# A change to a kernel

A Trainium2 kernel in Tile. Each change is traced through the code before it is run; then its result is given, and at the end why.

## The inputs

From the reference program:

~~~python
kernel_name = 'mk_gnn_ffn_d4_gnn_r32_0f6aa9'
~~~

The reference program's inputs, by name, type and shape:

~~~text
x: float32 [3125, 256]
src: int32 [53125]
dst: int32 [53125]
edge_attr_64: float32 [53125, 64]
edge_type_8: int32 [53125]
L0_gnn_g0: float32 [256]
L0_gnn_b0: float32 [256]
L0_gnn_W1a: float32 [256, 256]
L0_gnn_b1a: float32 [256]
L0_gnn_g1: float32 [256]
L0_gnn_bt1: float32 [256]
L0_gnn_W1b: float32 [256, 256]
L0_gnn_b1b: float32 [256]
L0_gnn_W2a: float32 [256, 256]
L0_gnn_b2a: float32 [256]
L0_gnn_g2: float32 [256]
L0_gnn_bt2: float32 [256]
L0_gnn_W2b: float32 [256, 256]
L0_gnn_b2b: float32 [256]
L0_ffn_W_fx: float32 [256, 512]
L0_ffn_b_fx: float32 [512]
L0_ffn_W_x: float32 [256, 512]
L0_ffn_b_x: float32 [512]
L0_ffn_W_slice: float32 [64, 64]
L0_ffn_b_slice: float32 [64]
L0_ffn_W_q: float32 [64, 64]
L0_ffn_W_k: float32 [64, 64]
L0_ffn_W_v: float32 [64, 64]
L0_ffn_W_out: float32 [512, 256]
L0_ffn_b_out: float32 [256]
L0_ffn_temperature: float32 [1, 8, 1, 1]
L1_gnn_W: float32 [256, 256]
L1_gnn_att_src: float32 [4, 64]
L1_gnn_att_dst: float32 [4, 64]
L1_gnn_bias: float32 [256]
L1_gnn_lin_w: float32 [256, 256]
L1_gnn_lin_b: float32 [256]
L1_ffn_Wr: float32 [256, 8]
L1_ffn_br: float32 [8]
L1_ffn_ln_g: float32 [8, 256]
L1_ffn_ln_b: float32 [8, 256]
L1_ffn_W1: float32 [8, 256, 1024]
L1_ffn_b1: float32 [8, 1024]
L1_ffn_W2: float32 [8, 1024, 256]
L1_ffn_b2: float32 [8, 256]
L2_gnn_W1: float32 [256, 576]
L2_gnn_b1: float32 [256]
L2_gnn_W2: float32 [256, 256]
L2_gnn_b2: float32 [256]
L2_gnn_W_ih: float32 [768, 256]
L2_gnn_b_ih: float32 [768]
L2_gnn_W_hh: float32 [768, 256]
L2_gnn_b_hh: float32 [768]
L2_ffn_router_w: float32 [32, 256]
L2_ffn_router_b: float32 [32]
L2_ffn_W1: float32 [32, 256, 64]
L2_ffn_b1: float32 [32, 64]
L2_ffn_W2: float32 [32, 64, 256]
L2_ffn_b2: float32 [32, 256]
L3_gnn_basis: float32 [4, 256, 256]
L3_gnn_w_comp: float32 [8, 4]
L3_gnn_bias: float32 [256]
L3_ffn_router_w1: float32 [256, 128]
L3_ffn_router_b1: float32 [128]
L3_ffn_router_w2: float32 [128, 6]
L3_ffn_router_b2: float32 [6]
L3_ffn_expert_w1: float32 [6, 256, 256]
L3_ffn_expert_b1: float32 [6, 256]
L3_ffn_expert_w2: float32 [6, 256, 256]
L3_ffn_expert_b2: float32 [6, 256]
L3_ffn_expert_w3: float32 [6, 256, 256]
L3_ffn_expert_b3: float32 [6, 256]
~~~

## The kernel

This version passes the check below. Parts that the changes do not touch are left out, as marked.

~~~python
from contextlib import ExitStack
import concourse.bass as bass
import concourse.tile as tile
from concourse import mybir
from concourse.masks import make_identity
from concourse._compat import with_exitstack
F32 = mybir.dt.float32
F32R = mybir.dt.float32r
BF16 = mybir.dt.bfloat16
I32 = mybir.dt.int32
U32 = mybir.dt.uint32
AF = mybir.ActivationFunctionType
# ... lines 13 to 19 left out
P = 128
NT = 25
NP = NT * P
# ... lines 23 to 36 left out
def graph_kernel(ctx: ExitStack, tc: tile.TileContext, a: dict, out: bass.AP):
# ... lines 38 to 94 left out
    before = const.tile([P, P], F32, name="before", tag="before")
# ... lines 96 to 249 left out
    RE = 68
# ... lines 251 to 255 left out
    etab = table("edges", NS_ * P, RE)
# ... lines 257 to 266 left out
    def empty_slots(z, j0, j1):
        for j in range(j0, j1):
            i = nc.sync.dma_start(etab[j * SL * P:(j + 1) * SL * P, :].rearrange("(p b r) w -> p b (r w)", p=P, b=2),
                                  z[:, None, :].to_broadcast([P, 2, SL // 2 * RE]))
# ... lines 271 to 422 left out
    def record(pool, h):
        rec = pool.tile([P, EH, RE], F32, name="rec", tag="rec")
        c, t = h // 2, h % 2 * EH
        nc.sync.dma_start(rec[:, :, 4:RE], a["attr_run"].rearrange("(c p t) f -> c p t f", c=EC, p=P)[c, :, t:t + EH])
# ... lines 427 to 503 left out
            ns = slice(t * P, (t + n) * P)
            for m in range(KC):
                nc.scalar.activation(xT[:, m, ns], xT[:, m, ns], AF.Identity, bias=sc[:, m, 1:2], scale=sc[:, m, 0:1])
            hs = halves(work, [P, KC, 512], "h0")
            split(hs[0][:, :, :n * P], hs[1][:, :, :n * P], xT[:, :, ns])
            node_product(psum, u, t, n, hs, w1)
    def node_product(psum, u, t, n, hs, w):
        for j in range(n):
            js = slice(j * P, (j + 1) * P)
            po = psum.tile([P, D], F32, name="po", tag="po")
            chained(po, three([lambda c, h=h: h[:, c, js] for h in hs], [lambda c, w_=w_: w_[:, c, :] for w_ in w]))
            split(u[0][:, t + j, :], u[1][:, t + j, :], po)
    def one_hots(work, e, n):
        o = work.tile([P, 2, n, P], BF16, name="oab", tag=f"oab{n}", bufs=3)
        nc.vector.tensor_tensor(o, lane_b[:, None, None, :].to_broadcast([P, 2, n, P]),
                                e.rearrange("p n k -> p k n").unsqueeze(3).to_broadcast([P, 2, n, P]), ALU.is_equal)
        return o
    def count_block(work, psum, g, i, A):
        t, n = GRP[g]
        pa = psum.tile([P, 512], F32, name="pa", tag="pa")
        v = ends.rearrange("p (j i) k -> p j i k", i=SL)
        o = one_hots(work, v[:, t:t + n, i, 0:2], n)
        for j in range(n):
            pairs = [(o[:, 0, j, :], o[:, 1, j, :])]
            if i == t + j:
                r = one_hots(work, v[:, t + j, NT:SL, 0:2], 1)
                pairs += [(ident_b, ident_b), (r[:, 0, 0, :], r[:, 1, 0, :])]
            chained(pa[:, j * P:(j + 1) * P], pairs)
        nc.scalar.copy(A, pa[:, :n * P])
    def aggregate(psum, g, u, block, zT, bias, st):
        t, n = GRP[g]
        pz = [psum.tile([P, 512], F32, name=f"pz{m}", tag=f"pz{m}") for m in range(KC)]
        for i in range(NT):
            A = block(i)
            for m in range(KC):
                for k in range(2):
                    nc.tensor.matmul(pz[m][:, :n * P], lhsT=u[k][:, i, m * P:(m + 1) * P], rhs=A,
                                     start=(i == 0 and k == 0), stop=(i == NT - 1 and k == 1))
        for m in range(KC):
            nc.scalar.activation(zT[:, m, t * P:(t + n) * P], pz[m][:, :n * P], AF.Identity, bias=bias[:, m:m + 1])
            node_stats(st, m, g, zT)
    def gin_hidden(pool, work, zT, st, gam, bet):
        sc = pool.tile([P, KC, 2], F32, name="zc", tag="zc")
        for m in range(KC):
            nc.vector.tensor_copy(sc[:, m, :], batch_scale(st[:, m], gam[:, m:m + 1], bet[:, m:m + 1]))
        def group(t, n):
            ns = slice(t * P, (t + n) * P)
            for m in range(KC):
                nc.scalar.activation(zT[:, m, ns], zT[:, m, ns], AF.Relu, bias=sc[:, m, 1:2], scale=sc[:, m, 0:1])
            hs = halves(work, [P, KC, 512], "hz")
            split(hs[0][:, :, :n * P], hs[1][:, :, :n * P], zT[:, :, ns])
            return hs
        return group
    def gin_fast(s2, rpool):
        with tc.tile_pool(name="ginz", bufs=1) as zpool:
            zT = zpool.tile([P, KC, NP], F32, name="zT", tag="zT")
            st = zpool.tile([P, KC, 7, 6], F32, name="zst", tag="zst")
            u = halves(zpool, [P, NT, D], "u")
            five = {}
            with tc.tile_pool(name="gk", bufs=1) as keep:
                with tc.tile_pool(name="ends0", bufs=1) as pool:
                    state, *more = edge_ends(keep, pool)
                with tc.tile_pool(name="sortp", bufs=2, space=PSUM) as psum, tc.tile_pool(name="gi", bufs=1) as pool, \
                        tc.tile_pool(name="gsw", bufs=1) as swork, \
                        tc.tile_pool(name="giw", bufs=1) as iwork:
                    v = gin_vectors(zpool)
                    w1 = split_weight(pool, pool, a["L0_gnn_W1a"], "w1a")
                    z = keep.tile([P, SL // 2 * RE], F32, name="z", tag="z")
                    nc.gpsimd.memset(z, -1.0)
                    empty_slots(z, 0, 5)
                    recs = [record(rpool, h) for h in range(2)]
                    empty_slots(z, 5, 8)
                    chunk = sort_edges(swork, psum, state, *more)
                    empty_source = empty_sources(keep.tile([P, QT, RE], F32, name="zs", tag="zs"))
                    for c in range(EC):
                        chunk(c)
                        if c == 0:
                            gin_input(pool, iwork, psum, v, u, w1, zT)
                        for h in (2 * c, 2 * c + 1):
                            if h + 2 < 2 * EC:
# ... lines 584 to 591 stand in the diff
                                load_ends(g)
                    window_starts(swork, psum, state)
                    nc.vector.tensor_reduce(doubt[:, 0:1], state["bad"], AX.X, ALU.max)
                with tc.tile_pool(name="gap", bufs=2, space=PSUM) as psum, tc.tile_pool(name="gw", bufs=2) as work:
                    def counted(g, i):
                        t, n = GRP[g]
                        if i % 5 == 0:
                            five[0] = work.tile([P, 5, 512], F32R, name="A5", tag="A5", bufs=3)
                        A = five[0][:, i % 5, :n * P]
                        count_block(work, psum, g, i, A)
                        if i % 5 == 4:
                            nc.scalar.dma_start(acnt[i - 4:i + 1, :, t * P:(t + n) * P].rearrange("i p d -> p i d"),
                                                five[0][:, :, :n * P].bitcast(F32))
                        return A
                    for g in range(7):
                        aggregate(psum, g, u, lambda i: counted(g, i), zT, v["b1a"], st)
                with tc.tile_pool(name="erp", bufs=2, space=PSUM) as psum, tc.tile_pool(name="erw", bufs=2) as work:
                    end_rows(psum, work)
                    window_targets()
            with tc.tile_pool(name="gm", bufs=1) as pool, tc.tile_pool(name="gmw", bufs=2) as work, \
                    tc.tile_pool(name="gmp", bufs=2, space=PSUM) as psum:
                w1b, w2a = (split_weight(pool, pool, a[f"L0_gnn_W{k}"], f"w{k}") for k in ("1b", "2a"))
                hidden = gin_hidden(pool, work, zT, st, v["g1"], v["bt1"])
                for t, n in GRP:
                    hs = hidden(t, n)
                    h1 = work.tile([P, KC, 512], F32, name="h1", tag="h1")
                    for m in range(KC):
                        ms = slice(m * P, (m + 1) * P)
                        ph = psum.tile([P, 512], F32, name="ph", tag="ph")
                        chained(ph[:, :n * P], three([lambda c, w_=w_: w_[:, c, ms] for w_ in w1b],
                                                     [lambda c, h=h: h[:, c, :n * P] for h in hs]))
                        nc.scalar.activation(h1[:, m, :n * P], ph[:, :n * P], AF.Relu, bias=v["b1b"][:, m:m + 1])
                    h1s = halves(work, [P, KC, 512], "h1s")
                    split(h1s[0][:, :, :n * P], h1s[1][:, :, :n * P], h1[:, :, :n * P])
                    node_product(psum, u, t, n, h1s, w2a)
            with tc.tile_pool(name="g2w", bufs=2) as work, tc.tile_pool(name="g2p", bufs=2, space=PSUM) as psum, \
                    tc.tile_pool(name="s2w", bufs=1) as swork, tc.tile_pool(name="s2p", bufs=1, space=PSUM) as spsum:
                source_ends(s2, swork)
                chunk = sort_sources(s2, swork, spsum)
                send = send_sources(rpool, s2)
                def stored(g, i):
                    t, n = GRP[g]
                    if i % 5 == 0:
                        five[0] = work.tile([P, 5, 512], F32R, name="A5", tag="A5", bufs=3)
                        nc.sync.dma_start(five[0][:, :, :n * P].bitcast(F32),
                                          acnt[i:i + 5, :, t * P:(t + n) * P].rearrange("i p d -> p i d"))
                    return five[0][:, i % 5, :n * P]
                chunk(0)
                for g in range(7):
                    send()
                    chunk(g + 1)
                    aggregate(psum, g, u, lambda i: stored(g, i), zT, v["b2a"], st)
                send()
            with tc.tile_pool(name="gn", bufs=1) as pool, tc.tile_pool(name="gnw", bufs=2) as work, \
                    tc.tile_pool(name="gnp", bufs=4, space=PSUM) as psum:
                w2b = split_weight(pool, pool, a["L0_gnn_W2b"], "w2b")
                b2b = split_row(pool, pool, a["L0_gnn_b2b"], "b2b")
                hidden = gin_hidden(pool, work, zT, st, v["g2"], v["bt2"])
                for t, n in GRP:
                    hs = hidden(t, n)
                    for j in range(n):
                        js = slice(j * P, (j + 1) * P)
                        po = psum.tile([P, D], F32, name="po", tag="po")
                        chained(po, three([lambda c, h=h: h[:, c, js] for h in hs],
                                          [lambda c, w_=w_: w_[:, c, :] for w_ in w2b]) + [(ones2, b2b)])
                        add_relu(t + j, po)
    NQ, QT = 2 * NT, 10
    qtab = table("by_source", NQ * QT * P, RE)
    def empty_sources(z):
        nc.gpsimd.memset(z, 0.0)
# ... lines 662 to 669 stand in the diff
            nc.sync.dma_start(si[:, k, :].rearrange("p (c t) -> p c t", c=EC),
                              a[f"{s}_run"][0:EP].rearrange("(c p t) -> p c t", c=EC, p=P))
        hi = work.tile([P, ET], I32, name="hi2", tag="hi2")
        nc.vector.tensor_single_scalar(hi, si[:, 0, :], 6, op=ALU.arith_shift_right)
        nc.vector.tensor_copy(s2["half"], hi)
        nc.vector.tensor_single_scalar(hi, si[:, 0, :], 63, op=ALU.bitwise_and)
        nc.vector.tensor_copy(s2["place"], hi)
        nc.vector.tensor_copy(s2["to"], si[:, 1, :])
    def sort_sources(s2, work, psum):
        K = NQ
        total = work.tile([P, K], F32, name="tot2", tag="tot2")
        nc.vector.memset(total, 0.0)
        over = work.tile([P, ECT], F32, name="over2", tag="over2")
        nc.vector.memset(over, 0.0)
        def chunk(c):
            cs = slice(c * ECT, (c + 1) * ECT)
            oh = work.tile([P, ECT, K], BF16, name="oh", tag="oh")
            nc.vector.tensor_tensor(oh, iota[:, None, :K].to_broadcast([P, ECT, K]),
                                    s2["half"][:, cs].unsqueeze(2).to_broadcast([P, ECT, K]), ALU.is_equal)
            run, part = running(work, oh, K)
            cnt = work.tile([P, K], F32, name="cnt2", tag="cnt2")
            nc.vector.tensor_copy(cnt, part[:, 4, :])
            ps = psum.tile([P, 512], F32, name="pfx2", tag="pfx2")
            chained(ps[:, :K], [(upper, cnt), (ones, total)])
            nc.vector.tensor_tensor(total, total, cnt, ALU.add)
            bi = work.tile([P, 2, K], I32, name="bi", tag="bi")
            nc.vector.tensor_copy(bi[:, 0, :], ps[:, :K])
            nc.vector.tensor_single_scalar(bi[:, 1, :], bi[:, 0, :], 4, op=ALU.arith_shift_right)
            nc.vector.tensor_single_scalar(bi[:, 0, :], bi[:, 0, :], 15, op=ALU.bitwise_and)
            bb = work.tile([P, 2, K], BF16, name="bb", tag="bb")
            nc.vector.tensor_copy(bb, bi)
            nc.vector.tensor_tensor(part[:, 0:4, :], part[:, 0:4, :], bb[:, 0:1, :].to_broadcast([P, 4, K]), ALU.add)
            nc.vector.tensor_tensor(run, run, part[:, 0:4, :].unsqueeze(2).to_broadcast([P, 4, ECT // 4, K]), ALU.add)
            nc.vector.tensor_tensor(run, run, oh.rearrange("p (b t) k -> p b t k", b=4), ALU.mult)
            rk = work.tile([P, 2, ECT], F32, name="rk2", tag="rk2")
            nc.vector.tensor_reduce(rk[:, 0, :], run.rearrange("p b t k -> p (b t) k"), AX.X, ALU.add)
            nc.vector.tensor_tensor(oh, oh, bb[:, 1:2, :].to_broadcast([P, ECT, K]), ALU.mult)
            nc.vector.tensor_reduce(rk[:, 1, :], oh, AX.X, ALU.add)
            nc.vector.scalar_tensor_tensor(rk[:, 0, :], rk[:, 1, :], 16.0, rk[:, 0, :], op0=ALU.mult, op1=ALU.add)
            nc.vector.tensor_single_scalar(rk[:, 1, :], rk[:, 0, :], float(QT * P), op=ALU.is_ge)
            nc.vector.tensor_tensor(over, over, rk[:, 1, :], ALU.max)
            nc.vector.scalar_tensor_tensor(rk[:, 0, :], s2["half"][:, cs], float(QT * P), rk[:, 0, :],
                                           op0=ALU.mult, op1=ALU.add)
            nc.vector.scalar_tensor_tensor(rk[:, 0, :], rk[:, 1, :], float(FAR), rk[:, 0, :], op0=ALU.mult, op1=ALU.add)
            nc.vector.tensor_copy(s2["row"][:, cs], rk[:, 0, :])
            if c == EC - 1:
                nc.vector.tensor_reduce(doubt[:, 1:2], over, AX.X, ALU.max)
        return chunk
    def send_sources(pool, s2):
        n = 2 * EC
        recs = [record(pool, h) for h in range(2)]
        done = iter(range(n))
        def send():
            for h in (next(done), next(done)):
                if h + 2 < n:
                    recs.append(record(pool, h + 2))
                hs = slice(h * EH, (h + 1) * EH)
                rec = recs[h]
                nc.gpsimd.memset(rec[:, :, 2:4], 0.0)
                nc.gpsimd.tensor_copy(rec[:, :, 0:1], s2["place"][:, hs].unsqueeze(2))
                nc.gpsimd.tensor_copy(rec[:, :, 1:2].bitcast(I32), s2["to"][:, hs].unsqueeze(2))
                for t in range(EH):
                    apart(put_rows(qtab, s2["row"][:, h * EH + t:h * EH + t + 1], rec[:, t, :], NQ * QT * P), qtab)
        return send
    def msg_fast():
        ptab = dram.tile([2, NP, D], F32, name="msg_p", tag="msg_p")
        qrow = table("msg_q", NP, D)
        rtab = table("msg_r", NP, D + 2)
        with tc.tile_pool(name="msg", bufs=1) as keep:
            hmv = keep.tile([P, NT, 2], F32, name="hmv", tag="hmv")
            xs = halves(keep, [P, KC, NP], "mx")
            with tc.tile_pool(name="msgx", bufs=1) as xp, tc.tile_pool(name="msgw", bufs=2) as work, \
                    tc.tile_pool(name="msgp", bufs=2, space=PSUM) as psum:
                w1 = [split_weight(xp, work, a["L2_gnn_W1T"][k * D:(k + 1) * D, :], f"mw{k}") for k in range(2)]
                b1 = split_row(xp, xp, a["L2_gnn_b1"], "mb1")
                mv = ln_stats(X, NT)
                nc.vector.tensor_copy(hmv, mv)
                for t, n in GRP:
                    xl = work.tile([P, 4, D], F32, name="xl", tag="xl")
                    for j in range(n):
# ... lines 750 to 767 left out
            with tc.tile_pool(name="mw", bufs=1) as wp, tc.tile_pool(name="me", bufs=2) as work, \
# ... lines 769 to 783 left out
                for h in range(NQ):
# ... lines 785 to 787 left out
                    rec = work.tile([P, QT, RE + 64], F32, name="rec", tag="rec", bufs=3)
                    nc.sync.dma_start(rec[:, :, 0:RE], qtab[h * QT * P:(h + 1) * QT * P, :].rearrange("(t p) w -> p t w", p=P))
                    g = work.tile([P, QT, D], F32, name="g", tag="g", bufs=3)
                    for t in range(QT):
                        gather(g[:, t, :], qrow, rec[:, t, 1:2].bitcast(I32))
                    oS = rec[:, :, RE:RE + 64].bitcast(F32R)
                    nc.vector.tensor_tensor(oS, iota[:, None, :].to_broadcast([P, QT, 64]),
                                            rec[:, :, 0:1].to_broadcast([P, QT, 64]), ALU.is_equal)
                    L = work.tile([P, QT, P], F32R, name="L", tag="L")
                    lo = work.tile([64, QT, P], F32R, name="lo", tag="lo")
                    for q in range(0, QT, 4):
                        n = min(4, QT - q)
                        pt = psum.tile([P, 4, P], F32, name="pt", tag="pt")
                        for r in range(n):
                            nc.tensor.transpose(pt[:, r, :], rec[:, q + r, 4:RE + 64], ident)
# ... lines 803 to 805 left out
                    for q in range(0, QT, 2):
# ... lines 807 to 817 left out
                        for r in range(2):
                            nc.tensor.matmul(pa[:, 0:D + 2], lhsT=oS[:, q + r, :], rhs=m[:, r, :],
                                             start=(q + r == 0), stop=False)
                            nc.tensor.matmul(pa[:, 0:D], lhsT=oS[:, q + r, :], rhs=ml[:, r, :],
                                             start=False, stop=(q + r == QT - 1))
# ... lines 823 to 1250 left out
    def slice_attention():
# ... lines 1252 to 1263 left out
        with ExitStack() as st:
# ... lines 1265 to 1268 left out
            with tc.tile_pool(name="slx", bufs=1) as xpool:
                with tc.tile_pool(name="slp", bufs=2, space=PSUM) as psum:
# ... lines 1271 to 1288 left out
                    xT, _ = ln_turned(xpool, work, psum, "slxT")
# ... lines 1290 to 1376 left out
    def gat_general():
# ... lines 1378 to 1392 left out
        with tc.tile_pool(name="gat", bufs=1) as pool, tc.tile_pool(name="gatw", bufs=2) as work, \
# ... lines 1394 to 1400 left out
            xT, _ = ln_turned(pool, work, psum, "gatxT")
# ... lines 1402 to 1493 left out
    def msg_general():
# ... lines 1495 to 1503 left out
        ptab, qtab = table("msg_p", NP, D), table("msg_q", NP, D)
# ... lines 1505 to 1507 left out
        with tc.tile_pool(name="msg", bufs=1) as keep:
            with tc.tile_pool(name="msgw", bufs=2) as work, tc.tile_pool(name="msgp", bufs=2, space=PSUM) as psum:
                xT, mv = ln_turned(keep, work, psum, "msgxT")
                for t, n in GRP:
                    for tab, k0, bias in ((ptab, 0, mb1), (qtab, 2, None)):
# ... lines 1513 to 1525 left out
            def message(pool, psum, t):
# ... lines 1527 to 1532 left out
                gather(gq, qtab, col["dst"][:, t:t + 1])
# ... lines 1534 to 1585 left out
    def rel_general():
# ... lines 1587 to 1604 left out
        with tc.tile_pool(name="rel", bufs=1) as pool, tc.tile_pool(name="relw", bufs=2) as work, \
# ... lines 1606 to 1617 left out
            xT, _ = ln_turned(pool, work, psum, "relxT")
# ... lines 1619 to 1748 left out
    def moe_eight():
        E8, G, MG = 8, 256, 32
        tab, dtab = sorted_table("e8_rows", MG * G), table("e8_out", NP, D)
        with tc.tile_pool(name="moe", bufs=1) as keep:
# ... lines 1753 to 1833 left out
    def moe_thirty_two():
        E32, MG = 32, 56
        tab, dtab = sorted_table("e32_rows", MG * P), table("e32_out", NP, D)
        with tc.tile_pool(name="top1", bufs=1) as keep:
            with tc.tile_pool(name="top1r", bufs=1) as pool, tc.tile_pool(name="top1w", bufs=2) as work, \
# ... lines 1839 to 1857 left out
                _, tf = best(pool, lg, 32)
# ... lines 1859 to 1887 left out
    def moe_six():
        E6, G, MG = 6, 256, 30
        tab, dtab = sorted_table("e6_rows", MG * G), table("e6_out", NP, D)
        with tc.tile_pool(name="top2", bufs=1) as keep:
# ... lines 1892 to 2090 left out
~~~

## The check

Each version is built for the chip and then run in the instruction-level simulator with its race detector on. The run must end, and the outputs must be finite and agree with the reference within bounds. A version can fail by a data race, a semaphore race, a deadlock, NaN or inf, wrong values, a read of memory that it has not written, or a refusal by the build. The simulator fills memory that was never written with NaN and refuses most reads of bytes that still belong to an earlier tile. Tile gives a tile its slot at its first write; tiles of one tag take their slots in the order in which the code first writes them, while other ready work may be reordered; a deadlock over slots is found when the kernel is built. The race detector takes semaphore waits and drains, with what follows from them, as order. Queue order serves between TensorE's matmuls and transposes, except in the row-tile case below; on another engine it does not order a compute instruction's write after an earlier compute instruction's read, whatever the distance. It also counts as data races, when nothing orders them, two engines on one PSUM bank and 32-partition quadrant, reads included; two matmuls from different row tiles of one tiling mode into one bank and quadrant; and two Pool instructions in which different Q7 cores both read or both write the same 16 partitions, the cores being counted from each operand's start partition. A wait on an engine's compute instruction covers its earlier compute instructions. Most reads of SBUF or PSUM bytes last written under another tensor's name are refused, padding included.

## Change 1, to the kernel above

~~~diff
--- before.py
+++ after.py
@@ -584,8 +584,8 @@
                                 recs.append(record(rpool, h + 2))
                             if h % 2 == 0 and c + 2 < EC:
                                 empty_slots(z, TO[c + 1] + 1, TO[c + 2] + 1)
-                            for _ in range(2 * c):
-                                next(empty_source, None)
+                                for _ in range(2):
+                                    next(empty_source, None)
                             send_edges(recs[h], h, state)
                         for g in range(7):
                             if READY[g] == c:
@@ -662,8 +662,9 @@
         nc.gpsimd.memset(z[:, :, 0:1], -1.0)
         zf = z.rearrange("p b w -> p (b w)")
         for k in range(25):
-            yield nc.sync.dma_start(qtab.rearrange("(p k b r) w -> p k b (r w)", p=P, k=25, r=QT)[:, k],
-                                    zf[:, None, :].to_broadcast([P, 2, QT * RE]))
+            i = nc.sync.dma_start(qtab.rearrange("(p k b r) w -> p k b (r w)", p=P, k=25, r=QT)[:, k],
+                                  zf[:, None, :].to_broadcast([P, 2, QT * RE]))
+            yield tc.keep_in_program_order(i)
     def source_ends(s2, work):
         si = work.tile([P, 2, ET], I32, name="si2", tag="si2")
         for k, s in enumerate(("src", "dst")):
~~~

### Trace

1. Hunk one, in the `for c in range(EC)` loop of `gin_fast`: `for _ in range(2 * c): next(empty_source, None)`, run for every `h`, becomes `for _ in range(2)` and moves inside `if h % 2 == 0 and c + 2 < EC:`. It touches the pulls on `empty_source`, and so the fills of DRAM table `qtab`. Hunk two, in `empty_sources`: the yielded DMA is bound to `i` and passed through `tc.keep_in_program_order(i)`. It touches the same 25 fills and their source tile `zs`; shapes and tags stay.

2. Value of `EC`. `send_sources` sets `n = 2 * EC` with `iter(range(n))`. `send()` takes two items and is called seven times in the `g` loop plus once after it: 16 items, so `EC` must be at least 8. `chunk(0)` and `chunk(g + 1)` for g = 0..6 give chunks 0..7, and `doubt[:, 1:2]` is reduced at `c == EC - 1`. For every half record to be sent and the last chunk sorted, `EC` = 8.

3. Pulls before the change. For each c there are two values of h and 2c pulls each: c=0 gives 0, c=1 gives 4, c=2 gives 8, c=3 gives 12 (total 24), and c=4 offers 16, of which one yields the last fill. All 25 fills are issued; later pulls return `None`.

4. Pulls after the change. c=0: h=0 passes `h % 2 == 0` and 2 < 8, two pulls, k=0 and 1; h=1 fails the parity test. c=3: h=6 pulls k=6 and 7. c=5: h=10, 7 < 8, pulls k=10 and 11. c=6: 8 < 8 is false, none. c=7: none. The total is 6 × 2 = 12 fills, k = 0..11.

5. Is the generator drained elsewhere? `empty_source` is a local of `gin_fast`, whose body is fully printed once the diff is laid in. After the chunk loop come `window_starts`, the aggregate loops, `end_rows` and the `gm`, `g2w` and `gn` blocks. None calls `next(empty_source, None)`. A Python generator emits nothing that is not pulled, so fills k = 12..24 never become instructions.

6. Rows concerned. `qtab` has NQ * QT * P = 50 * 10 * 128 = 64000 rows. The view `(p k b r)` with p=128, k=25, b=2, r=10 puts fill k on rows p*500 + k*20 to +19. For p=0, rows 0..239 are filled and 240..499 are not; overall 30720 rows are filled and 33280 are left.

7. Could the scatter cover those rows? `put_rows` in `send()` writes one row per edge, at half * 1280 + rank, with ranks counted from 0 within each half. A rank at or above `float(QT * P)` goes to `FAR` and marks `over`. Complete coverage would need exactly 1280 edges in each of the 50 halves. The edge count of each half is not printed, but the fills exist for the slots above each half's count. In half 0 an unfilled band is rows 1240..1279 (p=2, k=12..13), the very tail of the half; in half 1 the tail ends at row 2559, and 2500 + 59 is k=2, filled, while 2240..2499 is unfilled. Drawn node degrees would have to saturate those bands in every half to hide the gap.

8. Who reads them? `msg_fast` runs `for h in range(NQ)` and loads `qtab[h * QT * P:(h + 1) * QT * P, :]`, every row, into `rec[:, :, 0:RE]`. Column 1, bitcast to I32, then serves as the index of `gather(g[:, t, :], qrow, ...)`. A never-written row has neither the -1.0 in column 0 nor a valid index. A NaN pattern taken as int32 is not one of the rows 0 to NP - 1 = 3199. Whether `gather` clips it is in left-out lines. Even so, columns 4..67 go through `nc.tensor.transpose(pt[:, r, :], rec[:, q + r, 4:RE + 64], ident)` as NaN, and a zero in `oS` does not remove a NaN message in the matmul.

9. Hunk two. Does holding order break the source tile? `zs` lies in `keep`, its memsets precede the first DMA at the first pull, and the DMA shape is unchanged. The body of `keep_in_program_order` is not printed, nor is what it returns; the pulled value is discarded, so a return of `None` does no harm. The number of pulls does not depend on it.

10. Weighing: the missing 13 fills are certain on every schedule. The first effect is the load of never-written `qtab` rows and their use as gather indices; NaN downstream would be its consequence. The forecast is a failure by a read of memory that was never written, with NaN as the alternative label.

Verdict before the run: it reads memory that it has not written, or goes out of bounds (chance of passing: 4 in 100).

### Result

The version produced NaN or inf.

~~~text
NonfiniteError: by_source_115 has 2720 nan elements, 3.125%
~~~

## Trying a fix

Step 4 found it: 12 of 25 fills. In `by_source_115`, 2720 NaN elements at `RE` = 68 are 40 rows, and 3.125% makes 1280 rows, one half; this fits step 7's rows 1240..1279. The six guarded passes must supply 25 pulls, so each needs five.

~~~diff
--- before.py
+++ after.py
@@ -585,5 +585,5 @@
                             if h % 2 == 0 and c + 2 < EC:
                                 empty_slots(z, TO[c + 1] + 1, TO[c + 2] + 1)
-                                for _ in range(2):
+                                for _ in range(5):
                                     next(empty_source, None)
                             send_edges(recs[h], h, state)
~~~

Five pulls at each of c = 0 to 4 issue k = 0..24, so every row of `qtab` is written, and c = 5 finds the generator empty. The fills still precede `send_sources` in the code and stay in program order. The remaining risk is that `keep_in_program_order`, whose body is not printed, leaves a fill unordered against a scatter or a load, a race that the NaN could have hidden. No tile or space is added, so a pass is likely. Chance of passing: 88 in 100.

The patched version passed the check.

The patched version passed: all 25 fills are issued. That it is right on a chip is not shown, as it was not run there. "so each needs five" is false: c = 0..4 take all the fills, and c = 5 finds none. The patch cures the fault. It gives up the pace of two pulls per pass; a drain of `empty_source` after the chunk loop could keep it. No run tested `keep_in_program_order` alone.

## Why change 1 failed

A generator issues only the DMAs that are pulled from it, and a table read in full must first be written in full, by fills or by scatters. This follows from `yield` in `empty_sources` and the load of all `NQ` halves in `msg_fast`. Before the change, `2 * c` pulls for every h offered more than 25.

By the code, a chip would be harmed (not run): stale rows would supply column 0, the gather index in column 1, and the data.

The trace in hindsight. The forecast was right about the cause, but it put the unwritten read first and NaN second, while the message reports NaN. Steps 4 and 5 decided it, and both hold. Step 7 is false in "Complete coverage would need exactly 1280 edges in each of the 50 halves": only unfilled bands need edges. By its own rows, half 1 is covered from row 2500 on, so 1220 edges suffice there. Step 10 put "their use as gather indices" in the first effect; the message names `by_source` data, with no gather. The result settles the doubt in step 7: edges did not cover the gap. Step 8 on `gather` and step 9 on `keep_in_program_order` rested on code that is not printed; the patched version keeps the second hunk and passed.

To carry over. When a change moves `next(generator, None)` under a condition, count the pulls over the whole loop against the generator's yields, because the default hides a surplus of pulls at the call and a shortfall raises nothing in any case; then find which rows the missing fills leave to a later full-table read.
